# A change to a kernel

A Trainium2 kernel in raw Bass. Each change is traced through the code before it is run; then its result is given, and at the end why.

## The kernel

This version passes the check below. Parts that the changes do not touch are left out, as marked.

~~~python
from contextlib import ExitStack
import numpy as np
import concourse.bass as bass
from concourse import mybir
ALU = mybir.AluOpType
ACT = mybir.ActivationFunctionType
AX = mybir.AxisListType
F32 = mybir.dt.float32
BF16 = mybir.dt.bfloat16
U32 = mybir.dt.uint32
U8 = mybir.dt.uint8
B, T, D, C = 32, 128, 128, 77
NB = 4
STREAMS = 2
PASSES = B // (NB * STREAMS)
N = NB * T
NC_ = NB * C
H, DH = 16, 8
# ... lines 19 to 21 left out
DI, NS, DTR, DC = 256, 16, 64, 4
# ... lines 23 to 28 left out
NESTED = ("L1f", "L2a")
LAST = 12
SCRATCH = 10304
ROWS = 128
USED = 72
HIDE = NEG * float(np.sqrt(DH))
HEADS = ("L0a", "L1x", "L2x", "L3a", "L3x")
# ... lines 36 to 55 left out
def maximum_picker():
    out = np.zeros((128, H), np.float32)
    for part in range(3):
        out[H * part + np.arange(H), np.arange(H)] = -1.0
    return out
def layouts(w):
# ... lines 62 to 74 left out
    p["L0a"] = {"q": by_dim(qkv[0:128].T), "k": by_dim(qkv[128:256].T), "v": qkv[256:384].T,
                "o": w["L0_attn_w_out"].T}
    p["L0x"] = {"q": w["L0_xattn_Wq"].T, "k": w["L0_xattn_Wk"].T, "v": w["L0_xattn_Wv"].T,
                "o": w["L0_xattn_Wo"].T, "qb": w["L0_xattn_bq"][:, None]}
    p["L0f"] = {"r": w["L0_ffn_router_kernel_DE"],
# ... lines 80 to 83 left out
    p["L1a"] = {"q": heads(w["L1_attn_P_q"]), "k": heads(w["L1_attn_P_k"]), "v": heads(w["L1_attn_P_v"]),
                "o": k_tiles(w["L1_attn_P_o"].transpose(0, 2, 1).reshape(H1 * DH1, D))}
    p["L1x"] = {"q": by_dim(w["L1_xattn_Wq"].T), "k": by_dim(w["L1_xattn_Wk"].T),
                "v": w["L1_xattn_Wv"].T, "o": w["L1_xattn_Wo"].T,
                "qb": bias_by_dim(w["L1_xattn_bq"]), "kb": bias_by_dim(w["L1_xattn_bk"])}
    p["L1f"] = {"r": w["L1_ffn_gate_w"], "g": w["L1_ffn_gamma"][:, None], "b": w["L1_ffn_beta"][:, None],
# ... lines 90 to 95 left out
    p["L2a"] = {"g": w["L2_attn_ln_g"][:, None], "b": w["L2_attn_ln_b"][:, None],
# ... lines 97 to 104 left out
    p["L2x"] = {"q": by_dim(w["L2_xattn_wq"].T), "k": by_dim(w["L2_xattn_wk"].T),
                "v": w["L2_xattn_wv"].T, "o": w["L2_xattn_wo"].T,
                "qb": bias_by_dim(w["L2_xattn_bq"]), "kb": bias_by_dim(w["L2_xattn_bk"])}
    p["L2f"] = {"r": w["L2_ffn_gate_w"], "w0": w["L2_ffn_w0"].T, "w1": w["L2_ffn_w1"].T}
    q, k = w["L3_attn_Wq"].T, w["L3_attn_Wk"].T
    qb, kb = w["L3_attn_bq"], w["L3_attn_bk"]
    p["L3a"] = {"q": by_dim(q), "k": by_dim(k), "v": w["L3_attn_Wv"].T, "o": w["L3_attn_Wo"].T,
# ... lines 112 to 116 left out
    p["L3x"] = {"q": by_dim(w["L3_xattn_Wq"].T), "k": by_dim(kv[:128].T), "v": kv[128:].T,
                "o": w["L3_xattn_Wout"].T}
    p["L3f"] = {"w1": w["L3_ffn_w1"].T, "conv": k_tiles(w["L3_ffn_conv_w"].reshape(HID, 3)),
# ... lines 120 to 126 left out
class Numbers:
    def __init__(self, known):
        self.final = known is not None
        self.known = known if self.final else {}
    def count(self, signal, name, number):
        names = self.known.setdefault(signal, {})
        assert names.setdefault(name, number) == number, (signal, name)
    def value(self, signal, name, i, ahead=0, by=1):
        if not self.final:
            return 1
        per_pass = self.known[signal]
        return i * (by * len(per_pass)) + by * (ahead * len(per_pass) + per_pass[name])
SIGNALS = dict(
    mask="DVE: the masked keys' row of a stream",
    top="DVE: maxima of scores", top_p="Pool: a step of the maxima's parts", top_t="PE: transposed maxima",
    top_a="ACT: they are in SBUF",
    heads="ACT: a group's unnormalised results are in SBUF", back="PE: they are transposed back",
    x_upd="DVE has updated the residual", ln_stat="DVE: statistics", ln_aggr="DVE: mean and variance",
    ln_var="DVE: variance + eps", ln_rstd="Pool: reciprocal deviation", ln_xn="DVE: normalised tile",
    ln_tr="PE: transposed normalised tile", ln_xT="ACT: it is in SBUF",
    proj="PE: a projection is in PSUM", proj_a="ACT has taken a projection", proj_d="DVE has taken a projection",
    proj_p="Pool has finished a projection",
    scores="PE: scores", shift="DVE: a step of the softmax's shift", prob="ACT: exponentials",
    prob_d="DVE: masked products of the linear attention",
    turn="PE: transposed probabilities", turned="ACT: they are in SBUF", pv="PE: probabilities times values",
    norm="DVE: a step of the normalisation", ctx_tr="PE: transposed heads", ctx_a="ACT: they are in SBUF",
    out="PE: output projection",
    rt_pe="PE: router", rt_d="DVE: router", rt_a="ACT: router",
    ff_pe="PE: hidden tile", ff_a="ACT: hidden tile", ff_d="DVE: hidden tile", dn_pe="PE: expert's output",
    dn_d="DVE: expert's output added",
    mb_pe="PE: Mamba", mb_a="ACT: Mamba", mb_d="DVE: Mamba", mb_p="Pool: Mamba",
    sc_bc="PE: a row of B or C on all partitions", sc_da="ACT: decay", sc_d="DVE: scan", sc_y="PE: state added to y",
    qf_pe="PE: quantised network", qf_a="ACT: quantised network", qf_d="DVE: quantised network",
    qf_p="Pool: quantised network",
)
LANDINGS = dict(
    wq="query parts are in DRAM", wk="key parts are in DRAM", wm="the masked keys' row is in DRAM",
# ... lines 164 to 170 left out
def declare(nc, ins, out, cols, rows, ctx):
    m = SharedNames()
    m.ins, m.out, m.cols, m.rows = ins, out, cols, rows
    def sb(name, shape, dt=F32):
        return ctx.enter_context(nc.sbuf_tensor("sb_" + name, shape, dt))
    m.W = {st: sb("weights_" + st, [128, width]) for st, (width, _) in cols.items()}
    m.brow3 = sb("bias_rows", [128, 128], BF16)
    m.mask8 = sb("mask8", [128, STREAMS, NC_], U8)
    m.sel3 = sb("sel3", [128, 32], BF16)
    m.Aneg = sb("Aneg", [128, 2 * NS])
    m.w2t = sb("w2t", [128, HID], BF16)
    m.identb = sb("identb", [128, 128], BF16)
    m.causalb = sb("causalb", [128, 128], BF16)
    m.wsc = sb("wsc", [128, 8])
    m.carrier = sb("carrier", [128, 6])
    m.xin = [sb(f"xin{s}", [128, NB, D]) for s in range(STREAMS)]
    m.x = [sb(f"x{s}", [128, NB, D]) for s in range(STREAMS)]
    m.xn = [sb(f"xn{s}", [128, NB, D]) for s in range(STREAMS)]
    m.xT = [sb(f"xT{s}", [128, N]) for s in range(STREAMS)]
    m.ctxT = [sb(f"ctxT{s}", [128, NC_]) for s in range(STREAMS)]
    m.st = [sb(f"st{s}", [128, NB, 6]) for s in range(STREAMS)]
    m.mv = [sb(f"mv{s}", [128, NB, 2]) for s in range(STREAMS)]
    m.ve = [sb(f"ve{s}", [128, NB]) for s in range(STREAMS)]
    m.rs = [sb(f"rs{s}", [128, NB]) for s in range(STREAMS)]
    m.small = [sb(f"small{s}", [128, 256]) for s in range(STREAMS)]
    m.idx = [sb(f"idx{s}", [128, NB, 8], U32) for s in range(STREAMS)]
    m.big = [sb(f"big{s}", [128, SCRATCH]) for s in range(STREAMS)]
    m.pick = sb("pick", [128, H], BF16)
    m.zerob = sb("zerob", [128, 128], BF16)
    m.topp = [sb(f"topp{s}", [128, ROWS], BF16) for s in range(STREAMS)]
    m.topT = [sb(f"topT{s}", [128, 2, T], BF16) for s in range(STREAMS)]
    def dram(name, n):
        return [nc.dram_tensor(f"{name}{s}", (ROWS, H, n), BF16, kind="Internal").ap() for s in range(STREAMS)]
    m.dq, m.dk = dram("query_parts", N), dram("key_parts", N)
    m.dkc, m.dkm = dram("context_key_parts", NC_), dram("masked_key_parts", NC_)
    m.bank = [[ctx.enter_context(nc.psum_tensor(f"bank{s}{k}", [128, 512], F32)) for k in range(4)]
              for s in range(STREAMS)]
    m.sem = [{name: ctx.enter_context(nc.semaphore(f"s_{name}{s}")) for name in [*SIGNALS, *LANDINGS]}
             for s in range(STREAMS)]
    m.s_w = {st: ctx.enter_context(nc.semaphore("s_w_" + st)) for st in cols}
    m.s_rows = ctx.enter_context(nc.semaphore("s_rows"))
    m.s_xin = [ctx.enter_context(nc.semaphore(f"s_xin{s}")) for s in range(STREAMS)]
    m.s_ctx = [ctx.enter_context(nc.semaphore(f"s_ctx{s}")) for s in range(STREAMS)]
    m.s_mask = [ctx.enter_context(nc.semaphore(f"s_mask_in{s}")) for s in range(STREAMS)]
    m.s_out = [ctx.enter_context(nc.semaphore(f"s_stored{s}")) for s in range(STREAMS)]
# ... lines 216 to 229 left out
class Attention:
    def __init__(self, m, key):
        self.key, self.m = key, m
        self.ctx = key.endswith("x")
        self.Tk = C if self.ctx else T
        self.wide = key == "L1a"
        self.single = key == "L0x"
# ... lines 237 to 240 left out
        self.scale = float(self.dh) ** -0.5
# ... lines 242 to 246 left out
        self.early = [t for t, x in enumerate(self.tiles(0)) if self.ctx and x[0][0] in "kv"]
        tiles = self.tiles(0)
        self.main = [t for t in range(len(tiles)) if t not in self.early]
        self.before = 0.5 * len(self.main) + 1.2
# ... lines 251 to 264 left out
    def bank(self, t):
        if t in self.early:
            return (0, 1, 3)[self.early.index(t) % 3]
        return t % 2 if self.wide else (0, 1, 3, 2)[t % 4]
    def w(self, name, lo=0, hi=None):
        at, width = self.col[name]
        return self.m.W[self.key][:, at + lo:at + (width if hi is None else hi)]
# ... lines 272 to 278 left out
        at = 8192 if self.wide else 4096
# ... lines 280 to 298 left out
    def tiles(self, block):
# ... lines 300 to 307 left out
        for n, dst in (("q", self.q), ("k", self.k)):
            bias = self.w(n + "b") if n + "b" in self.col else None
            out.append((n, "C" if n == "k" else "T", self.w(n), bias, (dst, 0)))
        out.append(("v", "V", self.w("v"), None, None))
        return out
    def taker(self, t, kind):
        if t in self.early:
            return "proj_a"
        return "proj_a" if t % 2 == 0 else "proj_d"
    def last_taken(self, block):
        last = {}
        tiles = self.tiles(block)
        for t in self.early + [t for t in range(len(tiles)) if t not in self.early]:
# ... lines 321 to 335 left out
def attention_project_pe(pe, g, m, A, free, block, t):
# ... lines 337 to 341 left out
    src = m.ctxT[s] if kind[0] == "C" or (kind[0] == "V" and A.ctx) else m.xT[s]
    if kind[0] == "V":
        brow = m.rows.get(A.key + "v")
        for b in range(NB):
            if brow is not None:
                pe.matmul(bank[0:A.Tk, 128 * b:128 * b + 128], bias_picker(m, brow, A.Tk), m.brow3[0:96, :],
                          start=True, stop=False)
            last = pe.matmul(bank[0:A.Tk, 128 * b:128 * b + 128],
                             src[:, b * A.Tk:(b + 1) * A.Tk], w, start=brow is None, stop=True)
    else:
        n = NC_ if kind[0] == "C" else N
        last = pe.matmul(bank[:, 0:n], w, src[:, 0:n], start=True, stop=True)
    last.then_inc(*g.one("proj", (A.key, block, t)))
    free[s, k] = (A.taker(t, kind), (A.key, block, t))
def attention_early_pe(pe, g, m, A, free):
    yield 0.0
    if A.early:
        pe.wait_ge(*g.context_at())
    for t in A.early:
        attention_project_pe(pe, g, m, A, free, 0, t)
def attention_pe(pe, g, m, A, free):
# ... lines 363 to 371 left out
    def output(block):
# ... lines 373 to 376 left out
        for b in range(NB):
            dst = m.bank[s][3][:, b * D:(b + 1) * D]
            if brow is not None:
                pe.matmul(dst, bias_picker(m, brow, T), m.brow3[0:96, :], start=True, stop=False)
            for pair in range(A.pairs):
                at = 128 * (A.pairs * block + pair)
                last = pe.matmul(dst, A.cT(s, pair)[:, b * T:(b + 1) * T], A.w("o", at, at + 128),
                                 start=brow is None and pair == 0, stop=pair == A.pairs - 1)
# ... lines 385 to 424 left out
    for tick in range(-1, A.period * A.blocks + 1):
# ... lines 426 to 429 left out
        if A.finished(tick) is not None:
            yield A.time(tick)
            turn_results(A.finished(tick))
        if A.finished(tick, 1) is not None:
# ... lines 434 to 444 left out
def attention_project_act(act, g, m, A, block, t):
    s = g.s
    name, kind, _w, bias, dst = A.tiles(block)[t]
# ... lines 448 to 459 left out
    elif bias is None:
# ... lines 461 to 463 left out
    else:
        n = NC_ if kind[0] == "C" else N
        act.activation(dst[0](s)[:, dst[1], :], bank[:, 0:n], ACT.Identity, bias=bias)\
           .then_inc(*g.one("proj_a", (A.key, block, t)))
def attention_early_act(act, g, m, A):
    yield 0.0
    if A.early:
        act.wait_ge(*g.at(*g.before))
    for t in A.early:
        attention_project_act(act, g, m, A, 0, t)
def attention_act(act, g, m, A):
# ... lines 475 to 478 left out
    def exponentials(block, k):
        act.wait_ge(*g.at("shift", (A.key, block, k, "e")))
        act.activation(A.p(s, k), A.p(s, k), ACT.Exp, scale=A.scale)\
# ... lines 482 to 512 left out
def attention_dve(dve, g, m, A):
    s = g.s
    def project(block, t):
        name, kind, _w, bias, dst = A.tiles(block)[t]
# ... lines 517 to 529 left out
        else:
# ... lines 531 to 534 left out
            else:
                dve.tensor_scalar(o, bank[:, 0:n], bias, None, ALU.add).then_inc(*g.one("proj_d", me))
# ... lines 537 to 550 left out
    def norm(block, u):
# ... lines 552 to 554 left out
        dve.reciprocal(rec, A.o(s)[:, :, A.dh]).then_inc(*g.one("norm", me + ("r",)))
# ... lines 556 to 596 left out
class Heads:
    def __init__(self, m, key):
        self.key, self.m = key, m
# ... lines 600 to 606 left out
        self.scale = float(DH) ** -0.5
# ... lines 608 to 611 left out
        self.before = 7.0 if self.ctx else 10.0 if self.rotated else 9.0
        self.last = self.units + self.pv_lag + 2
        self.early = ["k", "v"] if self.ctx else []
# ... lines 615 to 649 left out
        at, width = self.col[name]
        return self.m.W[self.key][:, at:at + width]
    def bias(self, name):
# ... lines 653 to 669 left out
        at = 8768 if name == "q" else 9536
# ... lines 671 to 688 left out
def heads_project_pe(pe, g, m, A, free, name):
# ... lines 690 to 692 left out
    src = m.ctxT[s] if A.ctx and name != "q" else m.xT[s]
# ... lines 694 to 704 left out
        last = pe.matmul(bank[:, 0:n], A.w(name), src[:, 0:n], start=True, stop=True)
# ... lines 706 to 830 left out
def heads_high_act(act, g, m, A, name):
# ... lines 832 to 839 left out
    else:
        act.wait_ge(*g.at("proj", (A.key, name)))
        src = m.bank[s][A.bank[name]][:, 0:parts.shape[2]]
        if A.bias(name) is None:
            ins = act.activation(parts[:, 0, :], src, ACT.Copy)
        else:
            ins = act.activation(parts[:, 0, :], src, ACT.Identity, bias=A.bias(name))
# ... lines 847 to 852 left out
def heads_early_act(act, g, m, A):
    yield 0.0
    if A.early:
# ... lines 856 to 860 left out
def heads_act(act, g, m, A):
# ... lines 862 to 872 left out
    def probabilities(u):
# ... lines 874 to 876 left out
        act.activation(A.pT(s, u).rearrange("p a b -> p (a b)"), A.psum(s, ("shifted", u))[0:A.Tk, :], ACT.Exp,
                       scale=A.scale).then_inc(*g.one("prob", (A.key, u)))
# ... lines 879 to 915 left out
def masked_keys_dve(dve, g, m, A):
    s = g.s
    dve.wait_ge(*g.mask_at())
    dve.tensor_scalar(A.hidden(s), m.mask8[0:H, s, :], -HIDE, HIDE, ALU.mult, ALU.add)\
       .then_inc(*g.one("mask", "made"))
def heads_rest_dve(dve, g, m, A, name):
# ... lines 922 to 924 left out
    if A.linear or A.rotated:
        ins = dve.tensor_tensor(A.whole(s, name), A.whole(s, name), parts[:, 0, :], ALU.subtract)
    else:
        src = m.bank[s][A.bank[name]][:, 0:parts.shape[2]]
        if A.bias(name) is None:
            ins = dve.tensor_tensor(A.whole(s, name), src, parts[:, 0, :], ALU.subtract)
        else:
            ins = dve.scalar_tensor_tensor(out=A.whole(s, name), in0=src, scalar=A.bias(name), in1=parts[:, 0, :],
                                           op0=ALU.add, op1=ALU.subtract)
    ins.then_inc(*g.one("proj_d", (A.key, name, "rest")))
def heads_low_dve(dve, g, m, A, name):
# ... lines 936 to 938 left out
    dve.tensor_tensor(parts[:, 2, :], A.whole(s, name), parts[:, 1, :], ALU.subtract)\
       .then_inc(*g.one("proj_d", (A.key, name, "low")))
def heads_early_dve(dve, g, m, A):
    if A.early:
# ... lines 943 to 949 left out
def heads_dve(dve, g, m, A, base):
# ... lines 951 to 958 left out
    def turned(name):
        n, k, table = name[0], len(name), A.w("cos" if len(name) == 1 else "sin")
        dve.wait_ge(*g.at("proj", (A.key, name)))
        dve.scalar_tensor_tensor(
            out=A.whole(s, n, k).rearrange("p (b t) -> p b t", t=T),
            in0=m.bank[s][A.bank[name]][:, :].rearrange("p (b t) -> p b t", t=T),
            scalar=A.bias(name), in1=table[:, None, :].to_broadcast([128, NB, T]),
# ... lines 966 to 981 left out
    def norm(group):
# ... lines 983 to 985 left out
        if A.linear:
            dve.tensor_scalar(rec, o[:, :, DH], 1e-6, None, ALU.max).then_inc(*g.one("norm", me + ("c",)))
            dve.wait_ge(*g.at("norm", me + ("c",)))
            dve.reciprocal(rec, rec).then_inc(*g.one("norm", me + ("r",)))
        else:
            dve.reciprocal(rec, o[:, :, DH]).then_inc(*g.one("norm", me + ("r",)))
# ... lines 992 to 996 left out
    def add():
        dve.wait_ge(*g.at("out", (A.key, 0)))
        src = m.x
        if base is m.xin:
            dve.wait_ge(*g.context_at())
            src = base
        dve.tensor_tensor(m.x[s].rearrange("p b d -> p (b d)"), m.bank[s][3][:, :],
                          src[s].rearrange("p b d -> p (b d)"), ALU.add)\
# ... lines 1005 to 1033 left out
def heads_pool(pool, g, m, A):
# ... lines 1035 to 1047 left out
    for group in range(4):
# ... lines 1049 to 1055 left out
        pool.tensor_tensor(rest, top, parts[:, 0:H], ALU.subtract).then_inc(*g.one("top_p", me + ("rest",)))
# ... lines 1057 to 1059 left out
        pool.tensor_tensor(parts[:, 2 * H:3 * H], rest, parts[:, H:2 * H], ALU.subtract)\
# ... lines 1061 to 1064 left out
    dst = A.dram(s, name)[0:USED].rearrange("(i j d) h n -> (d h) i j n", i=3, j=3)
# ... lines 1066 to 1078 left out
def heads_early_sp(sp, g, m, A):
    s = g.s
    if A.early:
        if A.masked:
            yield 0.001
            sp.wait_ge(*g.at("mask", "made"))
# ... lines 1085 to 1098 left out
def norm_dve(dve, g, m, key, src, dst, made=None):
    s = g.s
    yield 0.0 if made is None else 0.02
    if made is not None:
        dve.wait_ge(*g.at("ln_xn", made))
    elif g.before is None:
        dve.wait_ge(m.s_xin[s], g.loads())
    else:
        dve.wait_ge(*g.at(*g.before))
    for b in range(NB):
        last = dve.bn_stats(m.st[s][:, b, :], src[s][:, b, :])
    last.then_inc(*g.one("ln_stat", key))
    yield 0.002 if made is None else 0.022
    dve.wait_ge(*g.at("ln_stat", key))
    dve.memset(m.carrier[:, s:s + 1], 0.0)
    for b in range(NB):
        last = dve.bn_aggr(m.mv[s][:, b, :], m.st[s][:, b, :])
    last.then_inc(*g.one("ln_aggr", key))
    yield 0.004 if made is None else 0.024
    dve.wait_ge(*g.at("ln_aggr", key))
    dve.tensor_scalar(m.ve[s][:, :], m.mv[s][:, :, 1], EPS, None, ALU.add)\
       .then_inc(*g.one("ln_var", key))
    yield 0.01 if made is None else 0.03
    dve.wait_ge(*g.at("ln_rstd", key))
    for b in range(NB):
        last = dve.tensor_scalar(dst[s][:, b, :], src[s][:, b, :], m.mv[s][:, b, 0:1], m.rs[s][:, b:b + 1],
                                 ALU.subtract, ALU.mult)
    last.then_inc(*g.one("ln_xn", key))
def norm_pool(pool, g, m, key):
    s = g.s
    yield 0.03 if key in (k + "i" for k in NESTED) else 0.01
    pool.wait_ge(*g.at("ln_var", key))
    pool.tensor_tensor(m.rs[s][:, :], m.ve[s][:, :], m.const["neghalf"], ALU.pow)\
        .then_inc(*g.one("ln_rstd", key))
def turn_pe(pe, g, m, key, src, free):
    s = g.s
    yield 0.04
    if key == "L3f":
        pe.wait_ge(*g.at("qf_d", "r3"))
    else:
        pe.wait_ge(*g.at("ln_xn", (key + "i" if key in NESTED else key)))
    g.wait_free(pe, free, s, 2)
    for b in range(NB):
        last = pe.transpose(m.bank[s][2][:, b * T:(b + 1) * T], src[s][:, b, :], m.const["ident"])
    last.then_inc(*g.one("ln_tr", key))
    free[s, 2] = ("ln_xT", key)
def turn_act(act, g, m, key, gain=None, shift=None):
    s = g.s
    yield 0.042
    act.wait_ge(*g.at("ln_tr", key))
    if gain is None:
        act.activation(m.xT[s][:, :], m.bank[s][2][:, :], ACT.Copy).then_inc(*g.one("ln_xT", key))
    else:
        act.activation(m.xT[s][:, :], m.bank[s][2][:, :], ACT.Identity, bias=shift, scale=gain)\
           .then_inc(*g.one("ln_xT", key))
class Router:
    def __init__(self, m, key):
        self.m, self.key = m, key
        at = m.cols[key][1]["r"][0]
        self.w = m.W[key][:, at:at + E]
    def part(self, s, at, *shape):
        return cut(self.m.small[s], at, *shape)
# ... lines 1161 to 1168 left out
        last = pe.matmul(m.bank[s][3][:, E * b:E * b + E], m.xT[s][:, b * T:(b + 1) * T], R.w,
                         start=True, stop=True)
    last.then_inc(*g.one("rt_pe", R.key))
    free[s, 3] = ("rt_d", (R.key, "shift"))
def router_act(act, g, m, R):
# ... lines 1174 to 1176 left out
    act.activation(R.part(s, 80, NB, E), R.part(s, 80, NB, E), ACT.Exp).then_inc(*g.one("rt_a", (R.key, "e")))
    if R.key == "L0f":
        yield router_time(R.key, 8)
        act.wait_ge(*g.at("rt_d", (R.key, "gap")))
        act.activation(R.part(s, 224, NB), R.part(s, 224, NB), ACT.Exp).then_inc(*g.one("rt_a", (R.key, "x")))
def router_time(key, step):
    return 0.05 + (0.06 if key == "L2f" else 0.008) * step
def router_dve(dve, g, m, R):
# ... lines 1185 to 1190 left out
    p = lambda s: R.part(s, 80, NB, E)
    top = lambda s: R.part(s, 112, NB, 8)
    idx = lambda s: R.part(s, 144, NB, 2)
    w = lambda s: R.part(s, 152, NB, 2)
    cw = lambda s: R.part(s, 160, NB, E)
    tmp = lambda s: R.part(s, 192, NB, E)
    a1 = lambda s: R.part(s, 224, NB)
    a2 = lambda s: R.part(s, 228, NB)
# ... lines 1199 to 1203 left out
    step("shift", dve.tensor_tensor(p(s), R.logits(s), wide(a1(s)), ALU.subtract))
# ... lines 1205 to 1209 left out
    step("rec", dve.reciprocal(a2(s), a1(s)))
# ... lines 1211 to 1217 left out
        last = dve.max(top(s)[:, b, :], p(s)[:, b, :])
# ... lines 1219 to 1223 left out
        last = dve.max_index(m.idx[s][:, b, :], top(s)[:, b, :], p(s)[:, b, :])
# ... lines 1225 to 1228 left out
    if R.key == "L0f":
        yield router_time(R.key, 8)
        step("gap", dve.tensor_tensor(a1(s), top(s)[:, :, 1], top(s)[:, :, 0], ALU.subtract))
        yield router_time(R.key, 9)
        dve.wait_ge(*g.at("rt_a", (R.key, "x")))
        step("one", dve.tensor_scalar(a2(s), a1(s), 1.0, None, ALU.add))
        yield router_time(R.key, 10)
        after("one")
        step("w1", dve.reciprocal(w(s)[:, :, 0], a2(s)))
# ... lines 1238 to 1240 left out
    elif R.key == "L1f":
# ... lines 1242 to 1245 left out
        step("one", dve.reciprocal(a2(s), a1(s)))
# ... lines 1247 to 1274 left out
class Experts:
    def __init__(self, m, key):
        self.m, self.key = m, key
        self.gated = key == "L0f"
# ... lines 1279 to 1282 left out
        at = self.col[name][0]
# ... lines 1284 to 1340 left out
def experts_act(act, g, m, X):
# ... lines 1342 to 1347 left out
    for e in range(E):
        for f in range(X.ft):
# ... lines 1350 to 1357 left out
            else:
# ... lines 1359 to 1361 left out
                act.activation(X.h(s, e, f), m.bank[s][turn % 3][:, :], ACT.Gelu, bias=X.w("b1", t, t + 1))\
                   .then_inc(*g.one("ff_a", (X.key, e, f)))
            turn += 2 if X.gated else 1
def experts_dve(dve, g, m, X):
# ... lines 1366 to 1368 left out
    if not X.gated:
        dve.tensor_tensor(m.x[s][:, :, :], m.x[s][:, :, :], m.xn[s][:, :, :], ALU.add)\
# ... lines 1371 to 1402 left out
class Mamba:
    def __init__(self, m):
        self.m, self.key = m, "L2a"
        self.col = m.cols["L2a"][1]
    def w(self, name, lo=0, hi=None):
        at, width = self.col[name]
        return self.m.W["L2a"][:, at + lo:at + (width if hi is None else hi)]
# ... lines 1410 to 1423 left out
    def h(self, s, k):
        return self.m.xn[s].rearrange("p b d -> p (b d)") if k == 3 else cut(self.m.big[s], 6448 + 512 * k, N)
# ... lines 1426 to 1433 left out
    def at(self, way, part):
        return 0.06 + 0.45 * (way + part)
    def scan_at(self, way, n, part=0.0):
        return self.at(way, 0.15 + 0.8 * (n + part) / NS)
# ... lines 1438 to 1440 left out
def mamba_pe(pe, g, m, M, free):
    s = g.s
    for k in range(4):
        yield 0.05 + 0.001 * k
        pe.wait_ge(*g.at("ln_xT", "L2a"))
# ... lines 1446 to 1511 left out
        last = pe.matmul(m.bank[s][1][:, :], M.w("dim", 128 * way, 128 * way + 128), M.mo(s, way),
                         start=way == 0, stop=way == 1)
# ... lines 1514 to 1530 left out
def mamba_act(act, g, m, M):
# ... lines 1532 to 1537 left out
    for way in range(2):
# ... lines 1539 to 1555 left out
        for n in range(NS):
            for half in range(2):
# ... lines 1558 to 1563 left out
                act.activation(M.dA(s, half), M.dl(s, half), ACT.Exp,
                               scale=m.Aneg[:, NS * half + n:NS * half + n + 1])\
# ... lines 1566 to 1583 left out
        for at in (0, T + 3):
            last = pool.memset(M.xi(s, half)[:, :, at:at + 3], 0.0)
    last.then_inc(*g.one("mb_p", "pad"))
def mamba_dve(dve, g, m, M):
# ... lines 1588 to 1595 left out
    dve.tensor_tensor(m.x[s][:, :, :], m.x[s][:, :, :], m.xn[s][:, :, :], ALU.add)\
       .then_inc(*g.one("x_upd", ("L2a", "res")))
    for way in range(2):
        for j in range(DC):
            for half in range(2):
                yield M.at(way, 0.005 * j)
                at = j if way == 0 else 6 - j
                src = M.xi(s, half)[:, :, at:at + T]
# ... lines 1604 to 1701 left out
    dve.tensor_tensor(m.x[s][:, :, :], m.x[s][:, :, :], cut(m.big[s], 4144, NB, T), ALU.add)\
       .then_inc(*g.one("x_upd", "L2a"))
def maps_pe(pe, g, m, free):
    s = g.s
    col = m.cols["L2f"][1]
    for k in range(2):
        yield 0.06
        pe.wait_ge(*g.at("ln_xT", "L2f"))
        g.wait_free(pe, free, s, k)
        for b in range(NB):
            dst = m.bank[s][k][:, b * D:(b + 1) * D]
            pe.matmul(dst, bias_picker(m, m.rows[f"L2f{k}"], T), m.brow3[0:96, :], start=True, stop=False)
            last = pe.matmul(dst, m.xT[s][:, b * T:(b + 1) * T],
                             m.W["L2f"][:, col[f"w{k}"][0]:][:, 0:D], start=False, stop=True)
        last.then_inc(*g.one("ff_pe", ("L2f", k)))
        free[s, k] = ("ff_a", ("L2f", k))
def maps_act(act, g, m):
    s = g.s
    for k in range(2):
        yield router_time("L2f", 3)
        act.wait_ge(*g.at("ff_pe", ("L2f", k)))
        act.activation(cut(m.big[s], 512 * k, N), m.bank[s][k][:, :], ACT.Silu)\
           .then_inc(*g.one("ff_a", ("L2f", k)))
def maps_dve(dve, g, m):
    s = g.s
    for k in range(2):
        yield 0.9 + 0.05 * k
        dve.wait_ge(*g.at("rt_d", ("L2f", "w")))
        dve.wait_ge(*g.at("ff_a", ("L2f", k)))
        if k == 1:
            dve.wait_ge(*g.at("dn_d", ("L2f", 0)))
# ... lines 1733 to 1737 left out
        last.then_inc(*g.one("dn_d", ("L2f", k)))
class Quantised:
    def __init__(self, m):
        self.m = m
        self.col = m.cols["L3f"][1]
    def w(self, name, lo=0, hi=None):
        at, width = self.col[name]
        return self.m.W["L3f"][:, at + lo:at + (width if hi is None else hi)]
# ... lines 1746 to 1757 left out
    def time(self, b, part):
        return 0.48 + 0.12 * (b + part)
    def sm(self, s, k, b=None):
        v = self.m.small[s]
        return v[:, 4 * k:4 * k + 4] if b is None else v[:, 4 * k + b:4 * k + b + 1]
def quantised_pe(pe, g, m, Q, free):
    s = g.s
    for j in range(4):
        k = j % 2
        yield 0.06 + 0.01 * j
        pe.wait_ge(*g.at("ln_xT", "L3f"))
# ... lines 1769 to 1801 left out
    free[s, 3] = ("x_upd", "L3f")
def quantised_act(act, g, m, Q):
# ... lines 1804 to 1809 left out
    for j in range(4):
        yield 0.16 + 0.06 * j
        act.wait_ge(*g.at("qf_d", ("conv", j, 2)))
        act.activation(Q.hs(s, j), Q.hs(s, j), ACT.Silu, bias=Q.w("convb", j, j + 1))\
# ... lines 1814 to 1824 left out
        for at in (0, T + 1):
            last = pool.memset(Q.hp(s, j)[:, :, at:at + 1], 0.0)
    last.then_inc(*g.one("qf_p", "pad"))
def quantise_tokens_dve(dve, g, m, Q):
# ... lines 1829 to 1834 left out
    dve.wait_ge(*g.at("ln_xn", "L3f"))
    step("abs", dve.scalar_tensor_tensor(out=Q.xq(s), in0=m.xn[s][:, :, :], scalar=-1.0, in1=m.xn[s][:, :, :],
# ... lines 1837 to 1845 left out
    step("rec", dve.reciprocal(Q.sm(s, 1), Q.sm(s, 0)))
# ... lines 1847 to 1851 left out
    step("inv", dve.reciprocal(Q.sm(s, 2), Q.sm(s, 1)))
    for b in range(NB):
        last = dve.tensor_scalar(Q.xq(s)[:, b, :], m.xn[s][:, b, :], Q.sm(s, 1, b), 127.0, ALU.mult, ALU.min)
# ... lines 1855 to 1861 left out
    for b in range(NB):
        last = dve.tensor_scalar(Q.xq(s)[:, b, :], Q.xq(s)[:, b, :], ROUND, Q.sm(s, 2, b),
                                 ALU.subtract, ALU.mult)
    step("r3", last)
def quantised_dve(dve, g, m, Q):
    s = g.s
    for j in range(4):
        for tap in range(3):
            yield 0.12 + 0.06 * j + 0.01 * tap
            src, w = Q.hp(s, j)[:, :, tap:tap + T], Q.w("conv", 3 * j + tap, 3 * j + tap + 1)
            if tap == 0:
                dve.wait_ge(*g.at("qf_a", ("h", j)))
                dve.wait_ge(*g.at("qf_p", "pad"))
                ins = dve.tensor_scalar(Q.hs(s, j), src, w, None, ALU.mult)
            else:
                dve.wait_ge(*g.at("qf_d", ("conv", j, tap - 1)))
                ins = dve.scalar_tensor_tensor(out=Q.hs(s, j), in0=src, scalar=w, in1=Q.hs(s, j),
                                               op0=ALU.mult, op1=ALU.add)
            ins.then_inc(*g.one("qf_d", ("conv", j, tap)))
    for b in range(NB):
# ... lines 1882 to 1898 left out
        step("mr", dve.reciprocal(Q.sm(s, 7, b), Q.sm(s, 6, b)))
# ... lines 1900 to 1913 left out
        step("q3", dve.tensor_scalar(Q.qb(s, b), Q.qa(s, b), ROUND, None, ALU.subtract))
    yield 0.96
    dve.reciprocal(Q.sm(s, 8), Q.sm(s, 7)).then_inc(*g.one("qf_d", "inv2"))
# ... lines 1917 to 1922 left out
        last = dve.scalar_tensor_tensor(out=m.x[s][:, b, :], in0=m.bank[s][3][:, b * D:(b + 1) * D],
                                        scalar=Q.sm(s, 8, b), in1=m.x[s][:, b, :], op0=ALU.mult, op1=ALU.add)
    last.then_inc(*g.one("x_upd", "L3f"))
class Gauge:
    def __init__(self, m, numbers, s):
        self.m, self.numbers, self.s = m, numbers, s
        self.i, self.ahead = None, 0
        self.before = None
        self.made = {}
        self.free = {}
    def start(self, i, ahead, before):
        self.i, self.ahead, self.before = i, ahead, before
        if before is None:
            self.made, self.free = {}, {}
    def at(self, signal, name):
        return self.m.sem[self.s][signal], self.numbers.value(signal, name, self.i, self.ahead)
    def one(self, signal, name):
        self.made[signal] = self.made.get(signal, 0) + 1
        self.numbers.count(signal, name, self.made[signal])
        return self.m.sem[self.s][signal], 1
    def landed(self, signal, name):
        return self.m.sem[self.s][signal], self.numbers.value(signal, name, self.i, self.ahead, 16)
    def landing(self, signal, name):
        return self.one(signal, name)[0], 16
    def loads(self):
        return self.i * 16 + (self.ahead * 16 + 16)
    def context_at(self):
        return self.m.s_ctx[self.s], self.loads()
    def mask_at(self):
        return self.m.s_mask[self.s], self.loads()
    def wait_free(self, pe, free, s, k):
        if (s, k) in free:
            pe.wait_ge(*self.at(*free[s, k]))
ORDER = ["L0a", "L0x", "L0f", "L1a", "L1x", "L1f", "L2a", "L2x", "L2f", "L3a", "L3x", "L3f"][:LAST]
SPAN = {"L0a": 94, "L0x": 32, "L0f": 90, "L1a": 151, "L1x": 107, "L1f": 135, "L2a": 345, "L2x": 160,
        "L2f": 32, "L3a": 120, "L3x": 145, "L3f": 74}
NORM_SPAN = 13
CUT0, CUT1 = 5, 7
def in_turn(first, second):
    streams = [first, second]
    due = [next(st, None) for st in streams]
    while due != [None, None]:
        s = min((t, s) for s, t in enumerate(due) if t is not None)[1]
        due[s] = next(streams[s], None)
def last_step(m, key):
    if key in ("L0f", "L1f"):
        return "dn_d", (key, E - 1)
    if key == "L2f":
        return "dn_d", (key, 1)
    if key in ("L2a", "L3f"):
        return "x_upd", key
    return "x_upd", (key, 3 if key == "L1a" else 0)
def run_sublayers(engine, m, g, keys, i, ahead, sublayer):
    start = now = 0.0
    for key in keys:
        n = ORDER.index(key)
        own = i
        if not isinstance(i, int):
            reg = engine.alloc_register()
            engine.reg_mov(reg, i)
            own = engine.snap(reg, min_val=0, max_val=PASSES - 2)
        g.start(own, ahead, last_step(m, ORDER[n - 1]) if n else None)
        for t in sublayer(g, key):
            now = max(now, start + (NORM_SPAN * t / 0.05 if t < 0.05 else
                                    NORM_SPAN + (SPAN[key] - NORM_SPAN) * (t - 0.05) / 0.95))
            yield now
        start += SPAN[key]
def run_passes(engine, m, numbers, sublayer, unrolled=None):
    g = [Gauge(m, numbers, s) for s in range(STREAMS)]
    early, late = (ORDER[:CUT0], ORDER[CUT0:]), (ORDER[:CUT1], ORDER[CUT1:])
    def part(first, second):
        in_turn(run_sublayers(engine, m, g[0], *first, sublayer),
                run_sublayers(engine, m, g[1], *second, sublayer))
    part((early[0], 0, 0), ([], 0, 0))
    def whole(i):
        part((early[1], i, 0), (late[0], i, 0))
        part((early[0], i, 1), (late[1], i, 0))
    if unrolled is not None:
        for i in unrolled(PASSES - 1):
            whole(i)
    else:
        with engine.Fori(0, PASSES - 1) as i:
            whole(i)
    part((early[1], PASSES - 1, 0), (late[0], PASSES - 1, 0))
    part(([], 0, 0), (late[1], PASSES - 1, 0))
def write_program(nc, m, numbers):
    A = {key: Attention(m, key) for key in ("L0x", "L1a")}
    S = {key: Heads(m, key) for key in HEADS}
    R = {key: Router(m, key) for key in ("L0f", "L1f", "L2f")}
    X = {key: Experts(m, key) for key in ("L0f", "L1f")}
    M = Mamba(m)
    Q = Quantised(m)
    at = m.cols["const"][1]
    m.const = {n: m.W["const"][:, a:a + width] for n, (a, width) in at.items()}
    inner = [t[:, :].rearrange("p (b d) -> p b d", d=D) for t in m.xT]
    quantised = [Q.xq(s) for s in range(STREAMS)]
    with nc.Block() as block:
        @block.tensor
        def _(pe):
            def sublayer(g, key):
# ... lines 2023 to 2028 left out
                yield from turn_pe(pe, g, m, key, inner if key in NESTED else quantised if key == "L3f" else m.xn,
# ... lines 2030 to 2038 left out
                if key == "L2a":
                    yield from mamba_pe(pe, g, m, M, free)
                if key == "L2f":
                    yield from maps_pe(pe, g, m, free)
                if key == "L3f":
                    yield from quantised_pe(pe, g, m, Q, free)
            setup_pe(pe, m)
            run_passes(pe, m, numbers, sublayer)
        @block.scalar
        def _(act):
            def sublayer(g, key):
                act.wait_ge(m.s_w[key], 16)
                if key in A:
                    yield from attention_early_act(act, g, m, A[key])
                if key in S:
                    yield from heads_early_act(act, g, m, S[key])
                if key in NESTED:
                    gain, shift = (m.W[key][:, a:a + 1] for a, _ in (m.cols[key][1]["g"], m.cols[key][1]["b"]))
                    yield from turn_act(act, g, m, key, gain, shift)
                else:
                    yield from turn_act(act, g, m, key)
                if key in A:
                    yield from attention_act(act, g, m, A[key])
                if key in S:
                    yield from heads_act(act, g, m, S[key])
                if key in R:
                    yield from router_act(act, g, m, R[key])
                if key in X:
                    yield from experts_act(act, g, m, X[key])
                if key == "L2a":
                    yield from mamba_act(act, g, m, M)
                if key == "L2f":
                    yield from maps_act(act, g, m)
                if key == "L3f":
                    yield from quantised_act(act, g, m, Q)
            setup_act(act, m)
            run_passes(act, m, numbers, sublayer)
        @block.vector
        def _(dve):
            def sublayer(g, key):
                dve.wait_ge(m.s_w[key], 16)
                base = m.xin if key == "L0a" else m.x
                if key in S:
                    yield from heads_early_dve(dve, g, m, S[key])
                yield from norm_dve(dve, g, m, key, base, m.xn)
                if key in NESTED:
                    yield from norm_dve(dve, g, m, key + "i", m.xn, inner, made=key)
                if key == "L3f":
# ... lines 2087 to 2095 left out
                if key == "L2a":
                    yield from mamba_dve(dve, g, m, M)
                if key == "L2f":
                    yield from maps_dve(dve, g, m)
                if key == "L3f":
                    yield from quantised_dve(dve, g, m, Q)
            setup_dve(dve, m)
            run_passes(dve, m, numbers, sublayer)
        @block.gpsimd
        def _(pool):
            def sublayer(g, key):
# ... lines 2107 to 2113 left out
                if key == "L2a":
                    yield from mamba_pool(pool, g, m, M)
                if key == "L3f":
                    yield from quantised_pool(pool, g, m, Q)
            setup_pool(pool, m)
            run_passes(pool, m, numbers, sublayer)
        @block.sync
        def _(sp):
            def load_x(i, s):
                lo = (i * STREAMS + s) * NB
                sp.dma_start(m.xin[s][:, :, :], m.ins["x"][lo:lo + NB].rearrange("b t d -> t b d"))\
                  .then_inc(m.s_xin[s], 16)
            def load_context(i, s):
                lo = (i * STREAMS + s) * NB
# ... lines 2128 to 2131 left out
            for key in ("L3f", "L0a", "L2a"):
                if key == "L0a":
                    for s in range(STREAMS):
# ... lines 2135 to 2137 left out
            for key in [key for key in m.W if key not in ("const", "L3f", "L0a", "L2a")]:
                sp.dma_start(m.W[key][:, :], m.ins["w_" + key]).then_inc(m.s_w[key], 16)
            def sublayer(g, key):
                s, number = g.s, g.i + g.ahead
                if key in S:
                    yield from heads_early_sp(sp, g, m, S[key])
                if key == "L0a" and number >= 1:
# ... lines 2145 to 2149 left out
                if key == "L0a" and number + 1 < PASSES:
                    yield 1.0
                    sp.wait_ge(*g.at("x_upd", ("L0a", 0)))
                    load_x(number + 1, s)
                if key == ORDER[-1]:
                    yield 1.0
                    lo = (number * STREAMS + s) * NB
# ... lines 2157 to 2160 left out
            run_passes(sp, m, numbers, sublayer, range)
            for s in range(STREAMS):
                sp.wait_ge(m.s_out[s], 16 * PASSES)
# ... lines 2164 to 2177 left out
def setup_act(act, m):
    act.wait_ge(m.s_w["const"], 16)
    act.wait_ge(m.s_w["L2a"], 16)
    at = m.cols["L2a"][1]["alog"][0]
    act.activation(m.Aneg[:, :], m.W["L2a"][:, at:at + 2 * NS], ACT.Exp).then_inc(m.s_pre_a, 1)
    act.wait_ge(m.s_pre_a, 1)
    act.activation(m.Aneg[:, :], m.Aneg[:, :], ACT.Copy, scale=-1.0).then_inc(m.s_pre_a, 1)
    act.wait_ge(m.s_pre_a, 2)
def setup_dve(dve, m):
# ... lines 2187 to 2194 left out
    dve.wait_ge(m.s_w["L3f"], 16)
    col = m.cols["L3f"][1]
    w = [m.W["L3f"][:, col[n][0]:col[n][0] + HID] for n in ("w1", "w2")]
    made = 1
    for k in range(2):
# ... lines 2200 to 2202 left out
        dve.wait_ge(m.s_pre_d, made + 1)
        dve.tensor_reduce(m.wsc[:, k:k + 1], t, AX.X, ALU.add).then_inc(m.s_pre_d, 1)
        made += 2
# ... lines 2206 to 2208 left out
    dve.wait_ge(m.s_pre_d, made + 1)
    dve.reciprocal(m.wsc[:, 4:6], m.wsc[:, 2:4]).then_inc(m.s_pre_d, 1)
    dve.wait_ge(m.s_pre_d, made + 2)
    made += 2
    for k in range(2):
        dve.tensor_scalar(w[k], w[k], m.wsc[:, 4 + k:5 + k], ROUND, ALU.mult, ALU.add).then_inc(m.s_pre_d, 1)
        dve.wait_ge(m.s_pre_d, made + 1)
        dve.tensor_scalar(w[k], w[k], ROUND, 1.0, ALU.subtract, ALU.min).then_inc(m.s_pre_d, 1)
        dve.wait_ge(m.s_pre_d, made + 2)
# ... lines 2218 to 2221 left out
        made += 3
# ... lines 2223 to 2226 left out
    dve.wait_ge(m.s_pre_d, made + 1)
    dve.tensor_tensor(raw, raw, parts[0:96, :], ALU.subtract).then_inc(m.s_pre_d, 1)
    dve.wait_ge(m.s_pre_d, made + 2)
    dve.tensor_copy(mid, raw).then_inc(m.s_pre_d, 1)
    dve.wait_ge(m.s_pre_d, made + 3)
    dve.tensor_copy(parts[32:64, :], mid[32:64])
    dve.tensor_tensor(parts[64:96, :], raw[64:96], mid[64:96], ALU.subtract).then_inc(m.s_pre_d, 1)
    assert made + 4 == PRE_D
def filler(m, name):
    return cut(m.big[1], 2048 if name == "q" else 2304, 256).bitcast(BF16)[0:ROWS - USED]
def setup_sp(sp, m):
    sp.wait_ge(m.s_pre_p, 3)
    n = 0
    for s in range(STREAMS):
        for dst, name in ((m.dq[s], "q"), (m.dk[s], "k"), (m.dkc[s], "k"), (m.dkm[s], "k")):
            width = dst.shape[2]
            src = filler(m, name)[:, None, 0:width].to_broadcast([ROWS - USED, H, width])
            sp.dma_start(dst[USED:ROWS], src).then_inc(m.s_fill, 16)
            n += 16
    sp.wait_ge(m.s_fill, n)
def setup_pool(pool, m):
    pool.wait_ge(m.s_w["const"], 16)
    pool.memset(filler(m, "k"), 0.0)
    pool.memset(filler(m, "q"), 0.0).then_inc(m.s_pre_p, 1)
    pool.wait_ge(m.s_pre_p, 1)
    pool.memset(filler(m, "q")[0:1], 1.0).then_inc(m.s_pre_p, 1)
    pool.memset(m.zerob[:, :], 0.0)
    for s in range(STREAMS):
        last = pool.memset(m.topp[s][:, :], 0.0)
    last.then_inc(m.s_pre_p, 1)
def kernel(**inputs):
    import concourse.bacc as bacc
    from concourse.bass_utils import run_bass_kernel_spmd
    w = {k: np.asarray(v) for k, v in inputs.items()}
    blocks = layouts(w)
    arrays, cols = {}, {}
    for st, parts in blocks.items():
        at, where = 0, {}
        for name, a in parts.items():
            assert a.shape[0] == 128, (st, name, a.shape)
            where[name] = (at, a.shape[1])
            at += a.shape[1]
# ... lines 2269 to 2289 left out
~~~

## The check

Each version is built for the chip and then run in the instruction-level simulator with its race detector on. The run must end, and the outputs must be finite and agree with the reference within bounds. A version can fail by a data race, a semaphore race, a deadlock, NaN or inf, wrong values, a read of memory that it has not written, or a refusal by the build. The simulator fills memory that was never written with NaN and refuses most reads of bytes that still belong to an earlier tile.

## Change 1, to the kernel above

~~~diff
--- before.py
+++ after.py
@@ -142,7 +142,8 @@
     top_a="ACT: they are in SBUF",
     heads="ACT: a group's unnormalised results are in SBUF", back="PE: they are transposed back",
     x_upd="DVE has updated the residual", ln_stat="DVE: statistics", ln_aggr="DVE: mean and variance",
-    ln_var="DVE: variance + eps", ln_rstd="Pool: reciprocal deviation", ln_xn="DVE: normalised tile",
+    ln_var="DVE: variance + eps", ln_rstd="Pool: reciprocal deviation",
+    ln_off="Pool: minus the mean in deviations", ln_xn="ACT: normalised tile",
     ln_tr="PE: transposed normalised tile", ln_xT="ACT: it is in SBUF",
     proj="PE: a projection is in PSUM", proj_a="ACT has taken a projection", proj_d="DVE has taken a projection",
     proj_p="Pool has finished a projection",
@@ -192,6 +193,8 @@
     m.mv = [sb(f"mv{s}", [128, NB, 2]) for s in range(STREAMS)]
     m.ve = [sb(f"ve{s}", [128, NB]) for s in range(STREAMS)]
     m.rs = [sb(f"rs{s}", [128, NB]) for s in range(STREAMS)]
+    m.nm = [sb(f"nm{s}", [128, NB]) for s in range(STREAMS)]
+    m.minus = sb("minus", [128, NB])
     m.small = [sb(f"small{s}", [128, 256]) for s in range(STREAMS)]
     m.idx = [sb(f"idx{s}", [128, NB, 8], U32) for s in range(STREAMS)]
     m.big = [sb(f"big{s}", [128, SCRATCH]) for s in range(STREAMS)]
@@ -1118,18 +1121,25 @@
     dve.wait_ge(*g.at("ln_aggr", key))
     dve.tensor_scalar(m.ve[s][:, :], m.mv[s][:, :, 1], EPS, None, ALU.add)\
        .then_inc(*g.one("ln_var", key))
-    yield 0.01 if made is None else 0.03
-    dve.wait_ge(*g.at("ln_rstd", key))
-    for b in range(NB):
-        last = dve.tensor_scalar(dst[s][:, b, :], src[s][:, b, :], m.mv[s][:, b, 0:1], m.rs[s][:, b:b + 1],
-                                 ALU.subtract, ALU.mult)
-    last.then_inc(*g.one("ln_xn", key))
 def norm_pool(pool, g, m, key):
     s = g.s
     yield 0.03 if key in (k + "i" for k in NESTED) else 0.01
+    pool.wait_ge(*g.at("ln_aggr", key))
+    pool.tensor_tensor(m.nm[s][:, :], m.mv[s][:, :, 0], m.minus[:, :], ALU.mult)
     pool.wait_ge(*g.at("ln_var", key))
     pool.tensor_tensor(m.rs[s][:, :], m.ve[s][:, :], m.const["neghalf"], ALU.pow)\
         .then_inc(*g.one("ln_rstd", key))
+    pool.wait_ge(*g.at("ln_rstd", key))
+    pool.tensor_tensor(m.nm[s][:, :], m.nm[s][:, :], m.rs[s][:, :], ALU.mult)\
+        .then_inc(*g.one("ln_off", key))
+def norm_act(act, g, m, key, src, dst, made=None):
+    s = g.s
+    yield 0.01 if made is None else 0.03
+    act.wait_ge(*g.at("ln_off", key))
+    for b in range(NB):
+        last = act.activation(dst[s][:, b, :], src[s][:, b, :], ACT.Identity, bias=m.nm[s][:, b:b + 1],
+                              scale=m.rs[s][:, b:b + 1])
+    last.then_inc(*g.one("ln_xn", key))
 def turn_pe(pe, g, m, key, src, free):
     s = g.s
     yield 0.04
@@ -2052,7 +2062,9 @@
                     yield from attention_early_act(act, g, m, A[key])
                 if key in S:
                     yield from heads_early_act(act, g, m, S[key])
+                yield from norm_act(act, g, m, key, m.xin if key == "L0a" else m.x, m.xn)
                 if key in NESTED:
+                    yield from norm_act(act, g, m, key + "i", m.xn, inner, made=key)
                     gain, shift = (m.W[key][:, a:a + 1] for a, _ in (m.cols[key][1]["g"], m.cols[key][1]["b"]))
                     yield from turn_act(act, g, m, key, gain, shift)
                 else:
@@ -2251,6 +2263,7 @@
     pool.wait_ge(m.s_pre_p, 1)
     pool.memset(filler(m, "q")[0:1], 1.0).then_inc(m.s_pre_p, 1)
     pool.memset(m.zerob[:, :], 0.0)
+    pool.memset(m.minus[:, :], -1.0)
     for s in range(STREAMS):
         last = pool.memset(m.topp[s][:, :], 0.0)
     last.then_inc(m.s_pre_p, 1)
~~~

### Trace

1. The diff, hunk by hunk.
 - SIGNALS: new `ln_off`; `ln_xn` is described as ACT's. One more semaphore per stream.
 - declare: `m.nm[s]` [128,4] fp32 per stream and one shared `m.minus` [128,4] fp32.
 - norm_dve: the wait on `ln_rstd`, the four `tensor_scalar` and DVE's `ln_xn` increment are removed.
 - norm_pool: wait `ln_aggr`, nm = mean * minus; the old pow; wait `ln_rstd`; nm = nm * rs, increment `ln_off`.
 - norm_act: new; waits `ln_off`, four Identity activations, increments `ln_xn`.
 - ACT's sublayer: norm_act for every key, and once more for a nested key with destination `inner` (a view of xT).
 - setup_pool: `pool.memset(m.minus[:, :], -1.0)` between zerob and topp.

2. Resources. The printed SIGNALS dictionary had 50 names; it now has 51, so two more semaphores. LANDINGS is partly left out, but about 100 are counted before it, so two more is small. SBUF grows by 3*16 = 48 data bytes per partition. The weight widths are left out, so no total can be formed.

3. Arithmetic. ACT computes scale*in + bias (the Trainium skill, ScalarE page). With scale rs and bias -mean*rs this gives (x - mean)*rs. `minus` is -1.0, so the sign is right. Slices [128,1] of nm and rs are legal pointer operands. `m.mv[s][:, :, 0]`, `minus` and nm are all [128,4] in SBUF, which Pool may read. Rounding differs at fp32 level only, and no wrong value follows from it.

4. Counting. Each engine has its own Gauges, and `made` counts per signal. Only ACT now makes `ln_xn`, only Pool makes `ln_off`. A pass's numbering of `ln_xn` is L0a=1, L0x=2, L0f=3, L1a=4, L1x=5, L1f=6, L1f+i=7, L2a=8, L2a+i=9, up to L3f=14: the same names in the same order as DVE had. Waiters in turn_pe, nested norm_dve and quantise_tokens_dve look the values up by name. No second engine increments it, so no semaphore race is found.

5. Can ACT's new waits form a cycle? For key L0x at time 0.01: DVE makes `ln_stat` at 0.0, `ln_aggr` at 0.002, `ln_var` at 0.004; Pool works at 0.01; ACT waits `ln_off` at 0.01; PE transposes at 0.04. For L1f the inner DVE part at 0.02 waits `ln_xn` of L1f from 0.01, then Pool and ACT act at 0.03. Every dependency points to an earlier or equal time, and in_turn breaks ties by stream alike on each engine. ACT's early work at 0.0 needs the context projections and not this sublayer's norm. No cycle is found.

6. Does removing DVE's own write of xn leave a DVE reader unordered? Nested norm_dve waits `ln_xn` of `made` before bn_stats. The residual adds `m.x + m.xn` for L1f and L2a come later in DVE's order, after that wait. quantise_tokens_dve has `dve.wait_ge(*g.at("ln_xn", "L3f"))`. These close RAW on xn and WAR between ACT's read of x and the L1f and L2a residual adds.

7. Does ACT overwrite xn or xT too early? ACT's write follows `ln_off`, `ln_var`, `ln_stat` of the new key, and DVE's stats wait `g.before`, the preceding residual update. The old PE reads feed that update. For L0a of pass 1, `before` is None, but DVE has already issued the stream's L3f work, including its reads of xn, and the later `ln_var` increment carries those accesses. For inner, xT's old readers precede the preceding residual update. Turn_act rewrites xT only after `ln_tr`. Closed.

8. Sources of the normalisation. For L0a, xin is reloaded only after `sp.wait_ge(*g.at("x_upd", ("L0a", 0)))`, which depends on ACT's normalised tile through PE. For L2f, the first update of x waits `ff_a`, which follows `ln_xT`. Closed.

9. nm, rs and mv across keys. The next key's `ln_aggr` follows the previous residual update, hence ACT's reads of nm and rs. For L1f+i it follows `ln_xn` of L1f by the nested wait. bn_aggr's overwrite of mv therefore also follows Pool's read. Closed.

10. The two Pool writes of nm. The first has no increment. The pow after it increments `ln_rstd`, and Pool waits for that before reading nm. Pool is strict FIFO per Q7 by the TensorE page of the Trainium skill, and each core works on the same partitions in all three, so the pow's completion on all cores covers the earlier multiply. This closes.

11. `minus`: who writes it, and is its first read ordered? Setup issues `pool.memset(m.minus[:, :], -1.0)`, then two topp memsets, the last with `then_inc(m.s_pre_p, 1)`, value 3. No Pool wait on 3 follows in setup_pool. The first reader is the L0a multiply of stream 0, behind only `ln_aggr` = 1 among the printed norm_pool lines.

12. Could `ln_aggr` carry that order? It comes from DVE, whose chain is `m.s_xin[0]` at 16, `ln_stat`, and setup_dve. The printed setup_dve waits on weights and s_pre_d, not s_pre_p; lines 2187-2194 are left out. The printed s_pre_p waiter at 3 is setup_sp; its place relative to the loads is left out. On the printed lines nothing orders the memset's completion before the multiply.

13. Is program order on Pool enough? Each core reads only partitions it wrote itself, so silicon's strict FIFO per Q7 favours it. The kernel's convention is stricter: setup_pool waits `m.s_pre_p, 1` between its two writes of filler q, setup_act ends on `act.wait_ge(m.s_pre_a, 2)` for Aneg, and the change waits on its own `ln_rstd`. A detector that wants a semaphore between same-engine dependent accesses would flag minus, whose write has no such wait. The later passes are covered, since Pool has by then met signals downstream of SP's fill.

14. Weighing. Numbers, cycles and the chains of xn, x, xT, nm, rs and mv hold. The only gap is the first read of `minus` after an unawaited Pool memset. Forecast: a data race on `minus` at the first L0a normalisation is somewhat more likely than a pass; it passes if hidden setup waits order it or Pool's queue order is accepted.

Verdict before the run: it fails with a data race (chance of passing: 44 in 100).

### Result

The version failed with a data race.

~~~text
RaceCondition: Single-core race (core 0)
READ(sb_minus) without proper synchronization with prior op WRITE(sb_minus) which is Pool instruction #9, but this READ is only synchronized with Pool instructions through #6.
Prior Instruction I-32262 :  PL Memset out=[dt.float32@sb_minus_set:[[4, 128], [1, 4]]] mode=Const constant=3212836864 
Current Instruction I-32266 :  PL TensorTensor wait:S[s_ln_aggr0]>=1 out=[dt.float32@sb_nm0_set:[[4, 128], [1, 4]]] in=[dt.float32@sb_mv0_set:[[8, 128], [2, 4]], dt.float32@sb_minus_set:[[4, 128], [1, 4]]] op=AluOpType.mult 
~~~

## Trying a fix

Step 11 found this fault. The read, I-32266 on `sb_minus`, waits only `s_ln_aggr0` >= 1 and is synchronized with Pool through #6; the unawaited memset I-32262 is #9. Pool must itself wait for `m.s_pre_p` at 3, once, after the setup memsets, before any pass starts.

~~~diff
--- before.py
+++ after.py
@@ -2268,4 +2268,5 @@
         last = pool.memset(m.topp[s][:, :], 0.0)
     last.then_inc(m.s_pre_p, 1)
+    pool.wait_ge(m.s_pre_p, 3)
 def kernel(**inputs):
     import concourse.bacc as bacc
~~~

The third increment sits on the last `topp` memset, which Pool issues after the memset of `minus`, so the wait covers both. The printed code makes exactly three increments, all on Pool and all before the wait, so no deadlock arises and `setup_sp` still sees 3. No space or numbering changes. The remaining risk is a second race in ACT's new reads or writes of `xn` and `xT`, hidden so far by the early stop; the chains of steps 6 to 10 speak against it. Chance of passing: 85 in 100.

The patched version passed the check.

The pass confirms that this wait removes the reported race and that no further fault was hidden behind it in the check; the patched version was not run on a chip. It is a cure that keeps the whole change. It gives up only Pool's freedom to enter the passes before its setup memsets finish. Setting `minus` before `pool.memset(filler(m, "q"), 0.0)` would let the printed wait for 1 cover it.

## Why change 1 failed

The rule that decides the case, which the message bears out: a Pool read needs a wait or an explicit drain that covers the earlier Pool write, and issue order does not count. Before the change, `norm_pool` read only `m.ve`, behind `ln_var`, and `m.const["neghalf"]`, whose load `setup_pool` awaits, so no buffer set by Pool's memset was read there.

On a chip, harm is unlikely. Both operands cover 128 partitions from start 0, so each Q7 core reads the 16 partitions it wrote. The GPSIMD page confines its warning to partitions that a different core wrote, and the TensorE page calls GPSIMD strict FIFO per Q7. Here the message is stricter than those pages. No chip was run.

The trace in hindsight. Steps 11 to 13 decided it: the unawaited memset, `ln_aggr` as the only printed wait on the first reader, and the doubt whether Pool's queue order counts. Recounted: 50 signal names become 51, 48 bytes are added, `ln_xn` of L3f is number 14 and `s_pre_p` ends at 3.

Step 12 rested partly on left-out lines of `setup_dve` and of SP's loads; the message settles that no hidden path ordered this read. Step 13's guess at a detector that wants a semaphore is confirmed. Its remark that later passes are covered rests on left-out lines and stays untested, since the patched version orders the memset before every pass. The failing run stopped too early to test the chains of steps 5 to 10; the patched version keeps them and passed, which agrees with those steps.

To carry over. When a change makes Pool read a buffer that an earlier Pool instruction wrote, such as a constant set up by memset, look for a chain of waits that starts at a semaphore which the writing instruction, or a later Pool compute instruction before the read, increments, and that ends in a Pool wait before the read, or for an explicit Pool drain between the two; the checker does not take Pool's issue order for either, even where each core reads only its own partitions.
